# A change to a kernel

A Trainium2 kernel in Tile for eight cores. Each change is traced through the code before it is run; then its result is given, and at the end why.

## The inputs

From the reference program:

~~~python
kernel_name = 'mk_conv_seq_d2_conv_nchw64_d6ac4a'
~~~

The reference program's inputs, by name, type and shape, before any split over the cores:

~~~text
x: bfloat16 [8, 64, 256, 256]
L0_conv_gauss_kernel: bfloat16 [9, 9]
L0_conv_w1: bfloat16 [64, 32]
L0_conv_b1: bfloat16 [32]
L0_conv_w2: bfloat16 [32, 1]
L0_conv_b2: bfloat16 [1]
L1_conv_Ws: bfloat16 [9, 64]
L1_conv_bs: bfloat16 [9]
L1_conv_W1: bfloat16 [12, 64]
L1_conv_b1: bfloat16 [12]
L1_conv_W2: bfloat16 [576, 12]
L1_conv_b2: bfloat16 [576]
L1_conv_std_ch: bfloat16 [576]
L1_conv_Wc: bfloat16 [64, 64, 3, 3]
L1_conv_bc: bfloat16 [64]
~~~

## The kernel

This version passes the check below. Parts that the changes do not touch are left out, as marked.

~~~python
import numpy as np
import ml_dtypes
import concourse.bass as bass
import concourse.tile as tile
from concourse import mybir
from concourse.libnrt import (
    PhysicalAddress,
    get_dma_mask_from_physical,
    logical_to_physical_core_id,
)
BF = mybir.dt.bfloat16
F32 = mybir.dt.float32
ALU = mybir.AluOpType
ACT = mybir.ActivationFunctionType
PSUM = bass.MemoryType.PSUM
C = 64
H = 256
W = 256
HID = 32
# ... lines 20 to 26 stand in the diff
LOW_ON_ACT = (3,)
SLOT_MODE = "ADPDPDPDA"
LOAD_AHEAD = 14
NX, NY = 17, 5
def input_shard_spec():
    return {"x": (("core_a", "core_b", "hbm"), None, None, None)}
# ... lines 33 to 40 left out
def _constants():
# ... lines 42 to 61 left out
    blocks = (p[:, None] // 32 == np.arange(4)[None, :]) * 1.0
    bfc = np.concatenate([ident, ones_row, sw, rb, blocks], axis=1)
    avg = np.zeros((128, 128))
    avg[p[:, None] % 64 == p[None, :] % 64] = 0.5
    fc = np.concatenate([avg, tapmask], axis=1)
    return bfc.astype(ml_dtypes.bfloat16), fc.astype(np.float32)
def kernel(tc: tile.TileContext, ins: dict, outs: list) -> None:
    nc = tc.nc
    V, S, G, PE, SP = nc.vector, nc.scalar, nc.gpsimd, nc.tensor, nc.sync
    x = ins["x"]
    out = outs[0]
    bfc_np, fc_np = _constants()
    bfc_d = nc.inline_tensor(bfc_np, name="bfc")
    fc_d = nc.inline_tensor(fc_np, name="fc")
    td = nc.dram_tensor("td", [23 * 24], BF)
    a_d = [nc.dram_tensor(f"a_d{g}", [2, 16, 512], BF) for g in range(5)]
    rz_d = [nc.dram_tensor(f"rz_d{i}", [2, 2048], BF) for i in range(NBAND)]
    enh_d = nc.dram_tensor("enh_d", [C, H, W], BF)
    land = nc.dram_tensor("land", [7, C, H * W], BF)
    npiece = len(PIECES)
    with tc.tile_pool(name="const", bufs=1) as cp:
        bfc = cp.tile(list(bfc_np.shape), BF, name="bfc")
        fc = cp.tile(list(fc_np.shape), F32, name="fcc")
        ident = bfc[:, 0:128]
        onesw = bfc[:, 128:287]
        sw = bfc[:, 287:411]
        rb = bfc[:, 411 : 411 + 896].rearrange("p (g m)->p g m", g=7)
        blocks = bfc[:, 1307:1311]
        avg = fc[:, 0:128]
        tapmask = fc[:, 128:137]
        stats = cp.tile([128, 4 * NBAND, 6], F32, name="stats")
        xrt = [cp.tile([128, 20, W], BF, name=f"xr{k}") for k in range(2)]
        xfirst = [
            xrt[u // 2][:].rearrange("p r w->p (r w)")[:, 2322 * (u % 2) : 2322 * (u % 2) + 2322]
            .rearrange("p (r w)->p r w", w=258)
            for u in range(EARLY)
        ]
        w = {}
        env = locals()
        env["prepare"] = lambda: _prepare(tc, ins, cp, env)
        _stage_a(tc, ins, cp, env)
        with tc.collective(
            replica_groups=[list(range(8))], shared_outs=[land[:, :, :]], sems=npiece
        ) as cc:
            _stage_b(tc, ins, outs, cp, cc, env)
def _prepare(tc, ins, cp, env):
    nc = tc.nc
    V, G, PE = (_InOrder(tc, e) for e in (nc.vector, nc.gpsimd, nc.tensor))
    tapmask, ident = env["tapmask"], env["ident"]
    w = env["w"]
# ... lines 112 to 117 left out
    ):
        w[name] = cp.tile(shape, dt, name=name)
    G.dma_start(out=w["bsr"][:], in_=bass.AP(ins["L1_conv_bs"], 0, [[0, 128], [1, 9]]))
    G.dma_start(out=w["wcn"][:], in_=ins["L1_conv_Wc"][:, :, :, :].rearrange("o c y x->o (c y x)"))
    G.dma_start(out=w["w1t"][:], in_=ins["L1_conv_W1"][:, :].rearrange("m c->c m"))
    G.dma_start(out=w["b1r"][:], in_=bass.AP(ins["L1_conv_b1"], 0, [[0, 128], [1, 12]]))
    for s in range(2):
        ps = slice(64 * s, 64 * s + 64)
        G.dma_start(out=w["wst"][ps, :], in_=ins["L1_conv_Ws"][:, :].rearrange("k c->c k"))
        G.dma_start(out=w["bcb"][ps, :], in_=ins["L1_conv_bc"][:].unsqueeze(1))
        G.dma_start(
            out=w["w2r"][ps].rearrange("c t m->c (t m)"),
            in_=ins["L1_conv_W2"][:, :].rearrange("(c t) m->c (t m)", t=9),
        )
        G.dma_start(out=w["b2r"][ps, :], in_=ins["L1_conv_b2"][:].rearrange("(c t)->c t", t=9))
        G.dma_start(out=w["sdr"][ps, :], in_=ins["L1_conv_std_ch"][:].rearrange("(c t)->c t", t=9))
    def layout(ptp):
        wst, wm, wsb, bsr, bsm, bsd, bsc, wcn, wc, bct, bcb, twice = (
            w[k] for k in ("wst", "wm", "wsb", "bsr", "bsm", "bsd", "bsc", "wcn", "wc", "bct", "bcb", "twice")
        )
        V.tensor_copy(bct[:], bcb[:])
        V.reduce_sum(wm[:], wst[:], axis=mybir.AxisListType.X)
        V.tensor_scalar(out=wm[:], in0=wm[:], scalar1=1.0 / 9, scalar2=None, op0=ALU.mult)
        V.memset(wsb[:], 0.0)
        for s in range(2):
            ps = slice(64 * s, 64 * s + 64)
            V.tensor_scalar(
                out=wsb[ps, 32 * s : 32 * s + 9], in0=wst[ps, :],
                scalar1=wm[ps, 0:1], scalar2=None, op0=ALU.subtract,
            )
        V.reduce_sum(bsm[:], bsr[:], axis=mybir.AxisListType.X)
        V.tensor_scalar(out=bsm[:], in0=bsm[:], scalar1=1.0 / 9, scalar2=None, op0=ALU.mult)
        V.tensor_scalar(out=bsd[:], in0=bsr[:], scalar1=bsm[:, 0:1], scalar2=None, op0=ALU.subtract)
        V.tensor_tensor(out=bsd[:], in0=bsd[:], in1=tapmask, op=ALU.mult)
        V.reduce_sum(bsc[:], bsd[:], axis=mybir.AxisListType.X)
        V.tensor_copy(twice[0:64, :], ident[0:64, 0:64])
        V.tensor_copy(twice[64:128, :], ident[64:128, 64:128])
        V.memset(wc[:], 0.0)
        wcv = wcn[:].rearrange("o (c t)->o c t", t=9)
        pw = ptp.tile([128, 14, 64], BF, name="pw", tag="pt")
        for t in range(9):
            for s in range(2):
                PE.transpose(
                    pw[64 * s : 64 * s + 64, t, :], wcv[:, :, t], ident[0:64, 0:64], tile_position=(0, 64 * s)
                )
        V.tensor_copy(wc[64:128, 0:3, 0:64], pw[64:128, 3:6, :])
        V.tensor_copy(wc[0:64, 3:6, 64:128], pw[0:64, 3:6, :])
        V.tensor_copy(wc[0:64, 0:3, 0:64], pw[0:64, 0:3, :])
        V.tensor_copy(wc[64:128, 0:3, 64:128], pw[64:128, 0:3, :])
        V.tensor_copy(wc[0:64, 3:6, 0:64], pw[0:64, 6:9, :])
        V.tensor_copy(wc[64:128, 3:6, 64:128], pw[64:128, 6:9, :])
    return layout
def _stage_a(tc, ins, cp, env):
    nc = tc.nc
    V, S, G, PE = (_InOrder(tc, e) for e in (nc.vector, nc.scalar, nc.gpsimd, nc.tensor))
    SP = _InOrder(tc, nc.sync)
    x = ins["x"]
    bfc, fc, ident, onesw, stats = (env[k] for k in ("bfc", "fc", "ident", "onesw", "stats"))
    td, a_d, rz_d, enh_d = (env[k] for k in ("td", "a_d", "rz_d", "enh_d"))
    with (
        tc.tile_pool(name="a1", bufs=1) as p1,
        tc.tile_pool(name="a2", bufs=2) as p2,
        tc.tile_pool(name="pk", bufs=1, space=PSUM) as pk,
        tc.tile_pool(name="pt", bufs=2, space=PSUM) as ptp,
        tc.tile_pool(name="pl", bufs=4, space=PSUM) as plp,
        tc.tile_pool(name="pz", bufs=1, space=PSUM) as pzp,
    ):
        xs = p1.tile([128, 33, 136, 8], BF, name="xs")
        xrt, xfirst = env["xrt"], env["xfirst"]
        def load_x(m, queue):
            xr = xrt[m % 2]
            o = 4 if m == 0 else 0
            n = 20 if m in (0, 7) else 16
            r0 = 16 * m
            for b in range(2):
                lo, hi = r0, r0 + 16
                if m == 0 and b == 1:
                    lo -= 4
                if m == 7 and b == 0:
                    hi += 4
                i0 = o - (r0 - lo)
                queue.dma_start(
                    out=xr[64 * b : 64 * b + 64, i0 : i0 + hi - lo, :],
                    in_=x[0, :, b * 128 + lo : b * 128 + hi, :],
                )
            if m == 0:
                G.memset(xr[0:64, 0:4, :], 0.0)
            if m == 7:
                G.memset(xr[64:128, 16:20, :], 0.0)
            return xr, o, n
# ... lines 208 to 250 stand in the diff
        def strips(m, e):
            xr, o, n = chunks[m]
            d0 = 0 if m == 0 else 16 * m + 4
            v = xr[:, 0:n, 4:252].rearrange("p r (k d)->p k r d", d=8)
            e.tensor_copy(xs[:, 1:32, d0 : d0 + n, :], v)
            e.tensor_copy(xs[:, 0, d0 : d0 + n, 4:8], xr[:, 0:n, 0:4])
            e.tensor_copy(xs[:, 32, d0 : d0 + n, 0:4], xr[:, 0:n, 252:256])
        hss = {}
        def kmap_hidden(g, jj, e=S, early=False):
            m = 2 * g + jj // 4
            xr, o, n = chunks[m]
            hp = (plp if early else pk).tile([128, 512], F32, name="hp", tag="lp" if early else "hp")
            for q in range(2):
                r = o + 4 * (jj % 4) + 2 * q
                PE.matmul(
                    hp[64 * q : 64 * q + 64, :], w1b[:], xr[:, r : r + 2, :],
                    start=True, stop=True, tile_position=(0, 64 * q),
                )
            hs = p2.tile([128, 512], BF, name="hs", bufs=9)
            if e is S:
                S.activation(hs[:], hp[:], ACT.Relu, bias=b1f[:, 0:1], scale=1.0)
            else:
                V.tensor_scalar(
                    out=hs[:], in0=hp[:], scalar1=b1f[:, 0:1], scalar2=0.0, op0=ALU.add, op1=ALU.max
                )
            hss[(g, jj)] = hs
        def kmap_sum(g, jjs):
            ksp = pk.tile([128, 128], F32, name="ksp", tag="hp")
            for jj in jjs:
                hs = hss.pop((g, jj))
                for ch in range(4):
                    off = 110 - 32 * ch - 2 * jj
                    PE.matmul(
                        ksp[:], w2w[:, off : off + 128], hs[:, 128 * ch : 128 * ch + 128],
# ... lines 285 to 287 left out
            S.activation(t0[:], ksp[:], ACT.Relu, bias=b2f[:, 0:1], scale=20.0)
            t1 = p1.tile([128, 128], F32, name="t1")
            S.activation(t1[:], t0[:], ACT.Square, bias=onec[:, 0:1], scale=1.0)
            return t1
        def kmap_out(t1, kg):
            t2 = p1.tile([128, 128], F32, name="t2")
            V.reciprocal(t2[:], t1[:])
            at = p1.tile([128, 128], BF, name="at")
            V.tensor_scalar(out=at[:], in0=t2[:], scalar1=-4.5, scalar2=None, op0=ALU.mult)
            SP.dma_start(
# ... lines 298 to 305 stand in the diff
                    in_=bass.AP(a_d[i // 2 if i < 4 else i // 4 + 1], b * 8192 + (i % 4) * 2048, [[0, 128], [1, 2048]]),
                )
                abs_[(i, b)] = ab
        def exponents(i, b):
            bt = p2.tile([128, 2, 32, 64], BF, name="bt", bufs=5)
            av = abs_.pop((i, b))[:].rearrange("p (r j c)->p j r c", r=8, j=32)
            for side in range(2):
                gv = gm[:, side, :].rearrange("p (r c)->p r c", r=8).unsqueeze(1)
                bv = bt[:, side, :, :].rearrange("p j (r c)->p j r c", r=8)
                V.tensor_tensor(
                    out=bv, in0=av, in1=gv.to_broadcast([128, 32, 8, 8]), op=ALU.mult
                )
            bts[(i, b)] = bt
        def exps(i, b):
            S.activation(bts[(i, b)][:], bts[(i, b)][:], ACT.Exp)
        def sums(i):
            zp = pzp.tile([128, 64], F32, name="zp")
            zps[i] = zp
            for j in range(32):
                for side in range(2):
                    for b in range(2):
                        PE.matmul(
                            zp[64 * b : 64 * b + 64, :], onesw[:, 63 - j : 127 - j],
                            bts[(i, b)][:, side, j, :],
                            start=(j == 0 and side == 0), stop=(j == 31 and side == 1),
                            tile_position=(0, 64 * b),
                        )
        def inverse_sums(i):
            rz = p2.tile([128, 64], BF, name="rz")
            with nc.allow_low_precision("weights are bf16"):
                V.reciprocal(rz[:], zps.pop(i)[:])
            for b in range(2):
                SP.dma_start(
# ... lines 339 to 341 left out
            for b in range(2):
                SP.dma_start(
                    out=rzb[64 * b : 64 * b + 64, :],
                    in_=bass.AP(rz_d[i], 2048 * b, [[0, 64], [1, 2048]]),
# ... lines 346 to 348 left out
        def turn(i, e):
# ... lines 350 to 352 left out
            pt = ptp.tile([128, 7, 128], BF, name="pt")
# ... lines 354 to 359 left out
            if e in ON_ACT:
                S.copy(xts[i][:, k0 : k0 + n, :], pt[:, 0:n, :])
            else:
                V.tensor_copy(xts[i][:, k0 : k0 + n, :], pt[:, 0:n, :])
        def lows(i, cidx):
# ... lines 365 to 367 left out
            for jj in range(8):
                j = 8 * cidx + jj
                for side in range(2):
                    for b in range(2):
                        PE.matmul(
                            lp[64 * b : 64 * b + 64, 64 * jj : 64 * jj + 64],
                            xt[:, j + side, 64 * b : 64 * b + 64],
                            bts[(i, b)][:, side, j, :],
                            start=side == 0, stop=side == 1,
                            tile_position=(0, 64 * b),
                        )
        def take_low(i, cidx):
            if cidx == 0:
                ts[i] = p2.tile([128, 2048], BF, name="t", bufs=2)
            e = S.copy if cidx in LOW_ON_ACT or i == NBAND - 1 else V.tensor_copy
            e(ts[i][:, 512 * cidx : 512 * cidx + 512], lps.pop((i, cidx))[:])
        def divide(i, e=G):
            t = ts[i]
            e.tensor_tensor(out=t[:], in0=t[:], in1=rzbs.pop(i)[:], op=ALU.mult)
        def add_x(i, engines=(G, G)):
            t = ts.pop(i)
# ... lines 389 to 392 left out
            for h, e in enumerate(engines):
                e.tensor_tensor(
# ... lines 395 to 397 left out
                    op=ALU.add,
                )
        def store(i):
            G.dma_start(
                out=enh_d[:, :, :].rearrange("c (b r) w->b c (r w)", b=2)[:, :, 2048 * i : 2048 * i + 2048],
                in_=enhs[i][:].rearrange("p r w->p (r w)"),
            )
        def statistics(i):
            ef = enhs.pop(i)[:].rearrange("p r w->p (r w)")
            for q in range(4):
# ... lines 408 to 436 stand in the diff
            nxt = i + 1 < NBAND
            if i in (1, 2):
                chunks[i + 3] = load_x(i + 3, SP)
            elif i in (5, 7):
                chunks[(i + 7) // 2] = load_x((i + 7) // 2, SP)
# ... lines 442 to 445 left out
            if nxt:
                exps(i + 1, 0)
                exponents(i + 1, 1)
            if kmap is not None:
                kmap_out(kmap, (i + 2) // 4 + 1)
                kmap = None
# ... lines 452 to 467 stand in the diff
            lows(i, 2)
            lows(i, 3)
            for cidx in range(2):
                take_low(i, cidx)
            if nxt:
# ... lines 473 to 478 stand in the diff
                take_low(i, cidx)
            if closes is not None:
# ... lines 481 to 498 stand in the diff
                        SP.dma_start(
# ... lines 500 to 509 stand in the diff
        store(i)
        statistics(i)
def _stage_b(tc, ins, outs, cp, cc, env):
    nc = tc.nc
    V, S, G, PE, SP = nc.vector, nc.scalar, nc.gpsimd, nc.tensor, nc.sync
    bfc, fc, ident, sw, rb, avg, tapmask, stats = (
        env[k] for k in ("bfc", "fc", "ident", "sw", "rb", "avg", "tapmask", "stats")
    )
    enh_d, land, out = env["enh_d"], env["land"], outs[0]
    npiece = env["npiece"]
    with (
        tc.tile_pool(name="b1", bufs=1) as p1,
        tc.tile_pool(name="bf", bufs=16) as pf,
        tc.tile_pool(name="b2", bufs=3) as p2,
    ):
        w = env["w"]
# ... lines 526 to 528 left out
        G, PE, V, S = (_InOrder(tc, e) for e in (nc.gpsimd, nc.tensor, nc.vector, nc.scalar))
# ... lines 530 to 533 left out
        with (
            tc.tile_pool(name="pm", bufs=2, space=PSUM) as pmp,
            tc.tile_pool(name="ps", bufs=1, space=PSUM) as psp,
            tc.tile_pool(name="pf", bufs=2, space=PSUM) as pfp,
        ):
            xbuf = env["xfirst"] + [p1.tile([128, 9, 258], BF, name=f"xu{i}")[:] for i in range(EARLY, NX)]
            ybuf = [p1.tile([128, 5, 258], BF, name=f"y{i}") for i in range(NY)]
            for i in range(EARLY, NX):
                G.memset(xbuf[i][:, :, 0:258:257], 0.0)
            for i in range(NY):
                G.memset(ybuf[i][:, :, 0:258:257], 0.0)
# ... lines 545 to 550 stand in the diff
                last = u == NUNIT - 1
                nr = 3 if last else 9
                xt = xbuf[u % NX]
                xu[u] = xt
                if u < EARLY:
                    return
                if last:
                    G.memset(xt[:, 0:nr, :], 0.0)
                for s in range(2):
                    lo, hi = 8 * u - 2 + s, 8 * u - 2 + s + nr
                    a, b = max(lo, 0), min(hi, H)
                    SP.dma_start(
                        out=xt[64 * s : 64 * s + 64, a - lo : b - lo, 1:257], in_=enh_d[:, a:b, :]
                    )
            def normalise(u, e=V):
                xt = xu[u]
                def norm(ps, r0, r1):
                    e.tensor_scalar(
                        out=xt[ps, r0:r1, 1:257], in0=xt[ps, r0:r1, 1:257],
                        scalar1=rstd[ps, 0:1], scalar2=nb[ps, 0:1], op0=ALU.mult, op1=ALU.add,
                    )
                if u == 0:
                    norm(slice(0, 128), 2, 9)
                    norm(slice(64, 128), 1, 2)
                elif u == NUNIT - 1:
                    norm(slice(0, 128), 0, 1)
                    norm(slice(0, 64), 1, 2)
                else:
                    norm(slice(0, 128), 0, 9)
            def dims(u):
                return (1, 256) if u == NUNIT - 1 else (2, 512)
            def xrows(u, r0, n):
                return xu[u][:, r0 : r0 + 2 * n - 1 : 2, :]
# ... lines 584 to 590 stand in the diff
                        xrows(u, 4 * q + 1, n // 256)[:, :, 1:257],
                        start=True, stop=True, tile_position=(0, 64 * q),
                    )
                f = pf.tile([128, 512], BF, name="f")
                fs[u] = f
                S.activation(f[0:np_, 0:n], fp[0:np_, 0:n], ACT.Identity, bias=bsc[0:np_, 0:1], scale=1.0)
                sq = p2.tile([128, 512], BF, name="sq", bufs=8)
# ... lines 598 to 604 stand in the diff
                    sq = ssq.pop(u)
                    for c in range(n // 128):
                        end = max(v for v in us if dims(v)[1] > 128 * c)
                        mm(
                            ss[32 * c : 32 * c + 32, :], sw[0:np_, 60 - 4 * ug : 92 - 4 * ug],
                            sq[0:np_, 128 * c : 128 * c + 128],
                            start=ug == 0, stop=u == end, tile_position=(0, 32 * c),
# ... lines 612 to 640 stand in the diff
                    return [(u, k, sl) for k, sl in enumerate(SLOTS)]
                return [(u, k, ("1", k)) for k in range(9)]
            pts = {}
            def spread(slot):
                u, k, sl = slot
                nq, n = dims(u)
# ... lines 647 to 656 left out
                else:
                    t = 6 + sl[1] if sl[0] == "S" else sl[1]
                    for q in range(nq):
# ... lines 660 to 662 left out
                    xv = xrows(u, dy, nq * n // 256)[:, :, dx : dx + 256].rearrange("p (q a) w->p q a w", q=nq)
                    n0 = nq
# ... lines 665 to 669 left out
                if mode == "D":
                    V.tensor_tensor(out=pv(pt), in0=pv(mp), in1=xv, op=ALU.mult)
                else:
                    mt = p2.tile([128, 2, 512], BF, name="mt", bufs=5)
                    S.copy(mt[:, 0:n0, 0:n], mp[:, 0:n0, 0:n])
                    if mode == "P":
                        G.tensor_tensor(out=pv(pt), in0=pv(mt), in1=xv, op=ALU.mult)
                    else:
                        return lambda: V.tensor_tensor(out=pv(pt), in0=pv(mt), in1=xv, op=ALU.mult)
            def add_up(slot):
                u, k, sl = slot
                nq, n = dims(u)
# ... lines 682 to 684 left out
                sp, pt = sps[u], pts.pop((u, k))
                if sl[0] == "P":
                    q = sl[2]
                    mine = [j for j in order if SLOTS[j][0] == "S" or SLOTS[j][2] == q]
# ... lines 689 to 691 left out
                else:
                    for q in range(nq):
                        mine = [j for j in order if sl[0] == "1" or SLOTS[j][0] == "S" or SLOTS[j][2] == q]
                        mm(sp[:, q, 0:n], ident, pt[:, q, 0:n], start=k == mine[0], stop=k == mine[-1])
                if k == order[-1]:
                    leaky(u)
            def leaky(u):
                nq, n = dims(u)
                sp = sps.pop(u)
                y = ybuf[u % NY]
                ys[u] = y
# ... lines 703 to 723 stand in the diff
                if u == first[pi] and h == 0 and e == 0:
# ... lines 725 to 731 stand in the diff
                        c_[:], wc[:, 3 * e + kx, :], y[:, 2 * h + e : 2 * h + e + 2, kx : kx + 256],
                        start=e == 0 and kx == 0, stop=e == 1 and kx == 2,
                    )
                if e == 0:
                    return
                ot = ots[pi]
                a = 4 * (u - first[pi]) + 2 * h
                ct = p2.tile([128, 2, 256], BF, name="ct")
                S.activation(ct[:], c_[:], ACT.Identity, bias=bct[:, 0:1], scale=1.0)
                G.tensor_tensor(
                    out=ot[:, a : a + 2, :], in0=ct[:], in1=xrows(u, 4 * h + 2, 2)[:, :, 1:257], op=ALU.add
# ... lines 743 to 745 left out
            def ship(pi):
                r0, r1 = 8 * first[pi], 8 * first[pi + 1]
                npair = (r1 - r0) // 2
                ot = ots.pop(pi)
                for arm in tc.SwitchCoreId([mybir.EngineType.Pool, mybir.EngineType.SP], n=128):
                    lg = arm.logical
                    r = lg % 8
                    if r == 0:
                        if pi == 0:
                            cc.wait_entry_barrier(synchronizes=[land[:, :, :]])
                        for s in range(2):
                            SP.dma_start(
                                out=out[0, :, r0:r1, :].rearrange("c (a b) w->b c a w", b=2)[s],
                                in_=ot[64 * s : 64 * s + 64, 0:npair, :],
# ... lines 760 to 762 left out
                        SP.dma_start(
# ... lines 764 to 766 left out
                    else:
                        dst = logical_to_physical_core_id(lg - r, arm.node_id_4, trn_type="TRN2")
                        pa = PhysicalAddress.from_phys(dst)
                        cc.remote_dma(
                            land[r - 1, :, W * r0 : W * r1].rearrange("c (a b w)->b c a w", b=2, w=W),
                            ot[:, 0:npair, :].rearrange("p a w->p (a w)"),
# ... lines 773 to 777 left out
            groups, u0 = [], 0
            for g in GROUPS:
                groups.append(list(range(u0, u0 + g)))
                u0 += g
            assert u0 == NUNIT
            for u in range(min(NUNIT, LOAD_AHEAD)):
# ... lines 784 to 789 left out
            V.scalar_tensor_tensor(
                out=m2[:, 1:2], in0=mv[:, 0:1], scalar=mv[:, 0:1], in1=mv[:, 1:2], op0=ALU.mult, op1=ALU.add
# ... lines 792 to 797 left out
            V.scalar_tensor_tensor(
                out=var[:], in0=ms[:, 0:1], scalar=ms[:, 0:1], in1=ms[:, 1:2], op0=ALU.mult, op1=ALU.subtract
            )
            V.tensor_scalar(out=var[:], in0=var[:], scalar1=0.0, scalar2=-1.0, op0=ALU.min, op1=ALU.mult)
            V.tensor_scalar(out=var[:], in0=var[:], scalar1=1e-5, scalar2=None, op0=ALU.add)
            S.activation(var[:], var[:], ACT.Sqrt)
            V.reciprocal(rstd[:], var[:])
            V.scalar_tensor_tensor(
                out=nb[:], in0=ms[:, 0:1], scalar=-1.0, in1=rstd[:], op0=ALU.mult, op1=ALU.mult
            )
            normalise(0)
            filt(0)
            normalise(2, G)
            normalise(3, G)
            pooled = p1.tile([128, 1], F32, name="pooled")
            V.scalar_tensor_tensor(
                out=pooled[:], in0=ms[:, 0:1], scalar=rstd[:, 0:1], in1=nb[:], op0=ALU.mult, op1=ALU.add
            )
            pob = p1.tile([64, 128], BF, name="pob")
            V.tensor_copy(pob[:], pooled[0:64, :].to_broadcast([64, 128]))
            hb = pmp.tile([128, 2, 512], F32, name="mp")
            PE.matmul(hb[:, 0, 0:12], pob[:], w1t[:], start=True, stop=True)
            normalise(1)
            filt(1)
            hv = p1.tile([128, 12], F32, name="hv")
            V.tensor_tensor(out=hv[:], in0=hb[:, 0, 0:12], in1=b1r[:], op=ALU.add)
            V.tensor_scalar(out=hv[:], in0=hv[:], scalar1=0.0, scalar2=None, op0=ALU.max)
            pr = p1.tile([128, 9, 12], F32, name="pr")
            V.tensor_tensor(out=pr[:], in0=w2r[:], in1=hv[:].unsqueeze(1).to_broadcast([128, 9, 12]), op=ALU.mult)
            cf = p1.tile([128, 9], F32, name="cf")
            V.reduce_sum(cf[:], pr[:], axis=X_)
            V.tensor_tensor(out=cf[:], in0=cf[:], in1=b2r[:], op=ALU.add)
            cm = p1.tile([128, 1], F32, name="cm")
            V.reduce_sum(cm[:], cf[:], axis=X_)
            V.tensor_scalar(out=cm[:], in0=cm[:], scalar1=1.0 / 9, scalar2=None, op0=ALU.mult)
            V.tensor_scalar(out=cf[:], in0=cf[:], scalar1=cm[:, 0:1], scalar2=None, op0=ALU.subtract)
            c2 = p1.tile([128, 9], F32, name="c2")
            V.tensor_tensor(out=c2[:], in0=cf[:], in1=cf[:], op=ALU.mult)
# ... lines 836 to 841 stand in the diff
                out=cf[:], in0=cf[:], scalar=cv[:, 0:1], in1=sdr[:], op0=ALU.mult, op1=ALU.mult
            )
            cq = p1.tile([128, 4, 32], BF, name="cq")
            V.tensor_copy(cq[:, :, 0:9], cf[:].unsqueeze(1).to_broadcast([128, 4, 9]))
            ctq = pmp.tile([128, 2048], BF, name="ctq", tag="mp")
            PE.transpose(ctq[:, 0:128], cq[:].rearrange("p a t->p (a t)"), ident)
            ce = p1.tile([128, 2, 2, 32], BF, name="ce")
            G.memset(ce[:], 0.0)
# ... lines 850 to 855 stand in the diff
                out=mselp[:].rearrange("p d (e c)->p d e c", e=2),
                in0=ctq[:, 0:128].rearrange("p (e c)->p e c", e=2).unsqueeze(1).to_broadcast([128, 3, 2, 64]),
                in1=tapmask[:, 0:6].rearrange("p (e d)->p d e", d=3).unsqueeze(3).to_broadcast([128, 3, 2, 64]),
                op=ALU.mult,
# ... lines 860 to 869 stand in the diff
                )
# ... lines 871 to 876 stand in the diff
                    load(u + LOAD_AHEAD)
                gi = group_of[u]
                g = groups[gi]
                todo, closes = [], False
                if gi + 1 < len(groups):
                    nx = groups[gi + 1]
                    k = u - g[0] + 1
                    goal = nx[0] + (len(nx) if k >= len(g) - 1 else -(-len(nx) * k // (len(g) - 1)))
# ... lines 885 to 892 stand in the diff
                    work.append((1, lambda: scale_filters(u + 1)))
                work += [(1, lambda v=v: filt(v)) for v in todo]
                if closes:
                    work.append((len(nx), lambda: square_sum(nx)))
                if later:
                    work.append((1, lambda: scale_filters(u + 1)))
                convs_ = [(3, lambda it=(u - 2, h, e): conv(*it)) for h in range(2) for e in range(2) if u >= 2]
                while convs_ or work:
                    if convs_:
                        queue.append(convs_.pop(0))
                    if work:
                        queue.append(work.pop(0))
            def take(batches_left):
                goal = sum(wt for wt, _ in queue) / max(1, batches_left)
                got = 0
                while queue and got + queue[0][0] / 2 <= goal + 0.01:
                    wt, f = queue.pop(0)
                    got += wt
                    f()
            def drain():
                while queue:
                    queue.pop(0)[1]()
            allslots = [s for u in range(NUNIT) for s in slots_of(u)]
            batches = [allslots[i : i + 2] for i in range(0, len(allslots), 2)]
            due = {}
            for b, batch in enumerate(batches):
                for u, k, _ in batch:
                    due[(u, k)] = b + (2 if SLOT_MODE[k] == "P" else 1)
            orders = {u: sorted(range(9), key=lambda k: (due[(u, k)], k)) for u in range(NUNIT)}
            started = -1
            waiting = []
            for b, batch in enumerate(batches):
                products = []
                for slot in batch:
# ... lines 927 to 936 stand in the diff
                ready = [w for w in waiting if w[0] <= b]
                waiting = [w for w in waiting if w[0] > b]
                older = min((w[1][0] for w in ready), default=0)
                for w in ready:
                    if w[1][0] == older:
                        add_up(w[1])
                take((9 * (u + 1) - 2 * b) // 2)
                for w in ready:
                    if w[1][0] != older:
# ... lines 946 to 951 stand in the diff
                    conv(NUNIT - 2, h, e)
~~~

## The check

Each version is built for the chip and then run in the instruction-level simulator with its race detector on. The run must end, and the outputs must be finite and agree with the reference within bounds. A version can fail by a data race, a semaphore race, a deadlock, NaN or inf, wrong values, a read of memory that it has not written, or a refusal by the build. The simulator fills memory that was never written with NaN and refuses most reads of bytes that still belong to an earlier tile. Tile gives a tile its slot at its first write; tiles of one tag take their slots in the order in which the code first writes them, while other ready work may be reordered; a deadlock over slots is found when the kernel is built. The race detector takes semaphore waits and drains, with what follows from them, as order. Queue order serves between TensorE's matmuls and transposes, except in the row-tile case below; on another engine it does not order a compute instruction's write after an earlier compute instruction's read, whatever the distance. It also counts as data races, when nothing orders them, two engines on one PSUM bank and 32-partition quadrant, reads included; two matmuls from different row tiles of one tiling mode into one bank and quadrant; and two Pool instructions in which different Q7 cores both read or both write the same 16 partitions, the cores being counted from each operand's start partition. A wait on an engine's compute instruction covers its earlier compute instructions. Most reads of SBUF or PSUM bytes last written under another tensor's name are refused, padding included.

## Change 1, to the kernel above

~~~diff
--- before.py
+++ after.py
@@ -20,7 +20,7 @@
 STD_SPATIAL = 1.4142135623730951 / 3
 NBAND = 16
 NUNIT = 33
-GROUPS = [4, 4, 6, 6, 6, 7]
+GROUPS = [2, 2, 4, 6, 6, 6, 7]
 PIECES = [2] * 14 + [1] * 4
 EARLY = 4
 ON_ACT = (1, 3, 4)
@@ -208,43 +208,36 @@
         warm = p1.tile([128, 1], F32, name="warm")
         G.memset(warm[:], 0.0)
         S.activation(warm[:], warm[:], ACT.Exp)
+        w1s = p1.tile([128, 32], BF, name="w1s")
+        b1t = p1.tile([128, 1], BF, name="b1t")
+        w2s = p1.tile([128, 1], BF, name="w2s")
+        b2t = p1.tile([128, 1], BF, name="b2t")
+        S.dma_start(out=w1s[:], in_=bass.AP(ins["L0_conv_w1"], 0, [[0, 2], [32, 64], [1, 32]]))
+        S.dma_start(out=b1t[:], in_=bass.AP(ins["L0_conv_b1"], 0, [[0, 4], [1, 32], [1, 1]]))
         chunks = {0: load_x(0, SP)}
+        S.dma_start(out=w2s[:], in_=bass.AP(ins["L0_conv_w2"], 0, [[0, 4], [1, 32], [1, 1]]))
+        S.dma_start(out=b2t[:], in_=bass.AP(ins["L0_conv_b2"], 0, [[0, 128], [1, 1]]))
+        chunks[1] = load_x(1, SP)
         tt = p1.tile([23, 24], BF, name="tt")
         V.memset(tt[:], 1e30)
         G.dma_start(out=tt[7:16, 7:16], in_=ins["L0_conv_gauss_kernel"][:, :])
         G.dma_start(out=td[:].rearrange("(a b)->a b", a=23), in_=tt[:])
+        S.dma_start(out=bfc[:], in_=env["bfc_d"][:, :])
+        gw = p1.tile([128, 192], BF, name="gw")
+        G.dma_start(out=gw[:, 0:184], in_=bass.AP(td, 0, [[24, 16], [1, 8], [1, 184]]))
+        G.dma_start(out=fc[:], in_=env["fc_d"][:, :])
         w1b = p1.tile([128, 64], BF, name="w1b")
         V.memset(w1b[:], 0.0)
         w2w = p1.tile([128, 238], BF, name="w2w")
         V.memset(w2w[:], 0.0)
-        b1t = p1.tile([128, 1], BF, name="b1t")
-        b2t = p1.tile([128, 1], BF, name="b2t")
+        onec = p1.tile([128, 1], F32, name="onec")
+        V.memset(onec[:], 1.0)
         for b in range(2):
-            S.dma_start(out=w1b[64 * b : 64 * b + 64, 32 * b : 32 * b + 32], in_=ins["L0_conv_w1"][:, :])
-        S.dma_start(out=b1t[:], in_=bass.AP(ins["L0_conv_b1"], 0, [[0, 4], [1, 32], [1, 1]]))
-        for g in range(4):
-            q, b = g // 2, g % 2
-            S.dma_start(
-                out=w2w[32 * g : 32 * g + 32, 110 + 16 * b + q : 111 + 16 * b + q],
-                in_=ins["L0_conv_w2"][:, :],
-            )
-        S.dma_start(out=b2t[:], in_=bass.AP(ins["L0_conv_b2"], 0, [[0, 128], [1, 1]]))
-        chunks[1] = load_x(1, S)
-        SP.dma_start(out=bfc[:], in_=env["bfc_d"][:, :])
-        grev = p1.tile([128, 2, 64], BF, name="grev")
-        for r in range(8):
-            for side, queue in enumerate((G, SP)):
-                queue.dma_start(
-                    out=grev[:, side, 8 * r : 8 * r + 8],
-                    in_=bass.AP(td, 24 * r + 8 * side, [[24, 16], [1, 8], [1, 8]]),
-                )
-        S.dma_start(out=fc[:], in_=env["fc_d"][:, :])
+            ps = slice(64 * b, 64 * b + 64)
+            V.tensor_copy(w1b[ps, 32 * b : 32 * b + 32], w1s[ps, :])
         b1f = p1.tile([128, 1], F32, name="b1f")
         V.tensor_copy(b1f[:], b1t[:])
         b2f = p1.tile([128, 1], F32, name="b2f")
-        V.tensor_scalar(out=b2f[:], in0=b2t[:], scalar1=20.0, scalar2=None, op0=ALU.mult)
-        onec = p1.tile([128, 1], F32, name="onec")
-        V.memset(onec[:], 1.0)
         gm = p1.tile([128, 2, 64], BF, name="gm")
         G.memset(xs[:, 0, :, 0:4], 0.0)
         G.memset(xs[:, 32, :, 4:8], 0.0)
@@ -298,8 +291,8 @@
                 out=a_d[kg][:, :, :].rearrange("b j (h n)->h (b j) n", h=4), in_=at[:]
             )
         bts, zps, rzbs, abs_, xts, lps, ts, enhs = ({} for _ in range(8))
-        def load_a(i):
-            for b in range(2):
+        def load_a(i, halves=(0, 1)):
+            for b in halves:
                 ab = p2.tile([128, 2048], BF, name="ab", bufs=3)
                 SP.dma_start(
                     out=ab[:],
@@ -408,29 +401,41 @@
                 V.bn_stats(stats[:, 4 * i + q, :], ef[:, 512 * q : 512 * q + 512])
         for jj in range(4):
             kmap_hidden(0, jj, e=(S, V)[jj % 2], early=True)
+        for g in range(4):
+            q, b = g // 2, g % 2
+            ps, col = slice(32 * g, 32 * g + 32), 110 + 16 * b + q
+            V.tensor_copy(w2w[ps, col : col + 1], w2s[ps, :])
+        V.tensor_scalar(out=b2f[:], in0=b2t[:], scalar1=20.0, scalar2=None, op0=ALU.mult)
         kmap_out(kmap_sum(0, range(4)), 0)
         load_a(0)
         for jj in range(4, 8):
             kmap_hidden(0, jj, early=True)
         strips(0, V)
-        V.tensor_copy(gm[:], grev[:, :, ::-1])
+        gv = gw[:].rearrange("p (r c)->p r c", c=24)
+        for side in range(2):
+            V.tensor_copy(
+                gm[:, side, :].rearrange("p (r c)->p r c", c=8),
+                gv[:, :, 8 * side : 8 * side + 8][:, ::-1, ::-1],
+            )
         kmap_out(kmap_sum(0, range(4, 8)), 1)
+        load_a(1, (0,))
         chunks[2] = load_x(2, SP)
-        load_a(1)
+        load_a(1, (1,))
         layout = env["prepare"]()
         for e in range(5):
             turn(0, e)
         for b in range(2):
             exponents(0, b)
             exps(0, b)
+        exponents(1, 0)
         strips(1, V)
         chunks[3] = load_x(3, SP)
         for jj in range(4):
             kmap_hidden(1, jj, e=V, early=True)
-        exponents(1, 0)
         strips(2, G)
         strips(3, G)
         sums(0)
+        layout(ptp)
         items = [(1, jj) for jj in range(4, 8)] + [(g, jj) for g in (2, 3) for jj in range(8)]
         kmap = None
         for i in range(NBAND):
@@ -452,16 +457,19 @@
             if i + 2 < NBAND:
                 load_a(i + 2)
             closes = None
-            for it in items[:2]:
-                kmap_hidden(*it)
-                if it[1] == 7:
-                    closes = it[0]
-            del items[:2]
+            def hide():
+                nonlocal closes
+                if items:
+                    it = items.pop(0)
+                    kmap_hidden(*it)
+                    if it[1] == 7:
+                        closes = it[0]
             if nxt:
                 turn(i + 1, 0)
                 turn(i + 1, 1)
             lows(i, 0)
             lows(i, 1)
+            hide()
             if nxt:
                 turn(i + 1, 2)
             inverse_sums(i)
@@ -473,6 +481,8 @@
                 exps(i + 1, 1)
                 turn(i + 1, 3)
                 turn(i + 1, 4)
+            if i < 10:
+                hide()
             if i + 2 < NBAND:
                 exponents(i + 2, 0)
             for cidx in range(2, 4):
@@ -481,18 +491,16 @@
                 kmap = kmap_sum(closes, range(8))
             if nxt and i > 1:
                 statistics(i - 2)
-            if i == 1:
-                layout(ptp)
             if nxt:
                 sums(i + 1)
             if i in (4, 6, 8, 10):
                 strips(i // 2 + 2, G)
-            if i == 12:
+            if i == 10:
                 for u in range(EARLY):
                     G.memset(xfirst[u][:, :, 0:258:257], 0.0)
                 G.memset(xfirst[0][:, 0:2, :], 0.0)
-            if i == 13:
-                for u in range(EARLY):
+            if i in (11, 12):
+                for u in (2 * i - 22, 2 * i - 21):
                     for s in range(2):
                         lo, hi = 8 * u - 2 + s, 8 * u + 7 + s
                         a = max(lo, 0)
@@ -500,10 +508,10 @@
                             out=xfirst[u][64 * s : 64 * s + 64, a - lo : hi - lo, 1:257], in_=enh_d[:, a:hi, :]
                         )
         i = NBAND - 1
+        statistics(i - 2)
         divide(i - 1, V)
         add_x(i - 1, (G, V))
         store(i - 1)
-        statistics(i - 2)
         statistics(i - 1)
         divide(i, V)
         add_x(i, (V, V))
@@ -545,6 +553,16 @@
             first = np.cumsum([0] + PIECES).tolist()
             piece_of = {u: pi for pi in range(npiece) for u in range(first[pi], first[pi + 1])}
             xu, fs, sfn_of, ys, ots, sps, ssq = {}, {}, {}, {}, {}, {}, {}
+            rp_use = []
+            def pf_tile(*a, **k):
+                while rp_use and rp_use[0] in on_vector:
+                    vector_step()
+                rp_use.clear()
+                return pfp.tile(*a, **k)
+            on_vector = []
+            def vector_step(n=1):
+                for _ in range(min(n, len(on_vector))):
+                    on_vector.pop(0)()
             def mm(*a, **k):
                 return PE.matmul(*a, **k)
             def load(u):
@@ -584,7 +602,7 @@
             def filt(u):
                 nq, n = dims(u)
                 np_ = 64 * nq
-                fp = pfp.tile([128, 512], F32, name="fp", tag="fp")
+                fp = pf_tile([128, 512], F32, name="fp", tag="fp")
                 for q in range(nq):
                     mm(
                         fp[64 * q : 64 * q + 64, 0:n], wsb[:],
@@ -598,7 +616,7 @@
                 S.activation(sq[0:np_, 0:n], fp[0:np_, 0:n], ACT.Square, bias=bsc[0:np_, 0:1], scale=1.0)
                 ssq[u] = sq
             def square_sum(us):
-                ss = pfp.tile([128, 128], F32, name="ss", tag="fp")
+                ss = pf_tile([128, 128], F32, name="ss", tag="fp")
                 for ug, u in enumerate(us):
                     nq, n = dims(u)
                     np_ = 64 * nq
@@ -612,29 +630,36 @@
                         )
                 sd = p1.tile([128, 128], F32, name="sd")
                 S.activation(sd[:], ss[:], ACT.Sqrt)
-                V.tensor_scalar(
-                    out=sd[:], in0=sd[:], scalar1=1.0 / STD_SPATIAL, scalar2=1e-10 / STD_SPATIAL,
-                    op0=ALU.mult, op1=ALU.add,
-                )
                 rc = p1.tile([128, 128], BF, name="rc")
-                with nc.allow_low_precision("bf16 filters"):
-                    V.reciprocal(rc[:], sd[:])
                 rs = p2.tile([128, 512], BF, name="rs", bufs=2)
-                V.tensor_tensor(
-                    out=rs[:].rearrange("p (b n)->p b n", b=4),
-                    in0=rc[:].unsqueeze(1).to_broadcast([128, 4, 128]),
-                    in1=env["blocks"].unsqueeze(2).to_broadcast([128, 4, 128]), op=ALU.mult,
-                )
+                def inverse():
+                    V.tensor_scalar(
+                        out=sd[:], in0=sd[:], scalar1=1.0 / STD_SPATIAL, scalar2=1e-10 / STD_SPATIAL,
+                        op0=ALU.mult, op1=ALU.add,
+                    )
+                    with nc.allow_low_precision("bf16 filters"):
+                        V.reciprocal(rc[:], sd[:])
+                def spread_out():
+                    V.tensor_tensor(
+                        out=rs[:].rearrange("p (b n)->p b n", b=4),
+                        in0=rc[:].unsqueeze(1).to_broadcast([128, 4, 128]),
+                        in1=env["blocks"].unsqueeze(2).to_broadcast([128, 4, 128]), op=ALU.mult,
+                    )
+                on_vector.append(inverse)
+                on_vector.append(spread_out)
                 for v in us:
                     sfn_of[v] = (rs, v - us[0])
             def scale_filters(u):
                 nq, n = dims(u)
                 np_ = 64 * nq
                 rs, ug = sfn_of[u]
-                rp = pfp.tile([128, 512], F32, name="rp", tag="fp")
+                rp = pf_tile([128, 512], F32, name="rp", tag="fp")
                 mm(rp[:, 0:n], rb[:, ug, :], rs[:, 0:n], start=True, stop=True)
                 f = fs[u]
-                V.tensor_tensor(out=f[0:np_, 0:n], in0=f[0:np_, 0:n], in1=rp[0:np_, 0:n], op=ALU.mult)
+                def apply():
+                    V.tensor_tensor(out=f[0:np_, 0:n], in0=f[0:np_, 0:n], in1=rp[0:np_, 0:n], op=ALU.mult)
+                on_vector.append(apply)
+                rp_use.append(apply)
             SLOTS = [("P", 0, 0), ("P", 0, 1), ("P", 1, 0), ("P", 1, 1), ("P", 2, 0), ("P", 2, 1), ("S", 0), ("S", 1), ("S", 2)]
             def slots_of(u):
                 if u < NUNIT - 1:
@@ -703,21 +728,24 @@
                 sb = p2.tile([128, 2, 512], BF, name="sb", bufs=2)
                 S.copy(sb[:, 0:nq, 0:n], sp[:, 0:nq, 0:n])
                 lk = p2.tile([128, 2, 512], BF, name="lk", bufs=2)
-                V.tensor_scalar(
-                    out=lk[:, 0:nq, 0:n], in0=sb[:, 0:nq, 0:n], scalar1=0.1, scalar2=None, op0=ALU.mult
-                )
                 npair = 4 if nq == 2 else 1
-                V.tensor_tensor(
-                    out=y[:, 0:npair, 1:257],
-                    in0=sb[:, 0:nq, 0:n].rearrange("p q (a w)->p (q a) w", w=256),
-                    in1=lk[:, 0:nq, 0:n].rearrange("p q (a w)->p (q a) w", w=256), op=ALU.max,
-                )
-                if u == 0:
-                    V.memset(y[0:64, 0, :], 0.0)
-                if u == NUNIT - 1:
-                    V.memset(y[64:128, 0, :], 0.0)
-                if u > 0:
-                    V.tensor_copy(ys[u - 1][:, 4, :], y[:, 0, :])
+                before = ys.get(u - 1)
+                def rest():
+                    V.tensor_scalar(
+                        out=lk[:, 0:nq, 0:n], in0=sb[:, 0:nq, 0:n], scalar1=0.1, scalar2=None, op0=ALU.mult
+                    )
+                    V.tensor_tensor(
+                        out=y[:, 0:npair, 1:257],
+                        in0=sb[:, 0:nq, 0:n].rearrange("p q (a w)->p (q a) w", w=256),
+                        in1=lk[:, 0:nq, 0:n].rearrange("p q (a w)->p (q a) w", w=256), op=ALU.max,
+                    )
+                    if u == 0:
+                        V.memset(y[0:64, 0, :], 0.0)
+                    if u == NUNIT - 1:
+                        V.memset(y[64:128, 0, :], 0.0)
+                    if u > 0:
+                        V.tensor_copy(before[:, 4, :], y[:, 0, :])
+                on_vector.append(rest)
             convs = {}
             def conv(u, h, e):
                 pi = piece_of[u]
@@ -725,7 +753,7 @@
                     ots[pi] = p2.tile([128, 8, 256], BF, name="ot")
                 y = ys[u]
                 if e == 0:
-                    convs[(u, h)] = pfp.tile([128, 2, 256], F32, name="cp", tag="fp")
+                    convs[(u, h)] = pf_tile([128, 2, 256], F32, name="cp", tag="fp")
                 c_ = convs[(u, h)]
                 for kx in range(3):
                     mm(
@@ -836,6 +864,9 @@
             cv = p1.tile([128, 1], F32, name="cv")
             V.reduce_sum(cv[:], c2[:], axis=X_)
             S.activation(cv[:], cv[:], ACT.Sqrt, scale=1.0 / 8)
+            square_sum(groups[0])
+            vector_step(2)
+            scale_filters(0)
             V.tensor_scalar(out=cv[:], in0=cv[:], scalar1=1e-10, scalar2=None, op0=ALU.add)
             V.reciprocal(cv[:], cv[:])
             V.scalar_tensor_tensor(
@@ -850,6 +881,7 @@
             for s in range(2):
                 ps = slice(64 * s, 64 * s + 64)
                 V.tensor_copy(ce[ps, :, s, 0:9], cf[ps, :].unsqueeze(1).to_broadcast([64, 2, 9]))
+            vector_step()
             ctp = pmp.tile([128, 2048], BF, name="ctp", tag="mp")
             PE.transpose(ctp[:, 0:128], ce[:].rearrange("p q s t->p (q s t)"), ident)
             V.tensor_tensor(
@@ -860,10 +892,6 @@
             )
             cts = p1.tile([128, 128], BF, name="cts")
             V.tensor_copy(cts[:], ctp[:, 0:128])
-            for u in groups[0][2:]:
-                filt(u)
-            square_sum(groups[0])
-            scale_filters(0)
             for t in (6, 7, 8, 0, 1, 2, 3, 4, 5):
                 G.tensor_scalar(
                     out=msel[:, t, :], in0=cts[:], scalar1=tapmask[:, t : t + 1], scalar2=None, op0=ALU.mult
@@ -871,6 +899,7 @@
             queue = []
             group_of = {u: gi for gi, g in enumerate(groups) for u in g}
             nfilt = len(groups[0])
+            nnorm = EARLY
             def window(u):
                 nonlocal nfilt
                 if u + LOAD_AHEAD < NUNIT:
@@ -885,8 +914,10 @@
                     todo = list(range(nfilt, max(goal, nfilt)))
                     nfilt = max(goal, nfilt)
                     closes = bool(todo) and nfilt == nx[0] + len(nx)
-                for v in todo:
-                    normalise(v)
+                nonlocal nnorm
+                for v in range(nnorm, min(nnorm + 2, u + 10, NUNIT)):
+                    on_vector.append(lambda v=v: normalise(v))
+                    nnorm = v + 1
                 later = u + 1 < NUNIT and sfn_of.get(u + 1) is None
                 work = []
                 if u + 1 < NUNIT and not later:
@@ -927,10 +958,12 @@
                     u = slot[0]
                     if u > started:
                         drain()
+                        vector_step(len(on_vector))
                         started = u
                         window(u)
                     products.append(spread(slot))
                     waiting.append((due[slot[:2]], slot))
+                vector_step(1 if len(on_vector) < 4 else 2)
                 for product in products:
                     if product is not None:
                         product()
@@ -946,6 +979,7 @@
                         add_up(w[1])
             for w in waiting:
                 add_up(w[1])
+            vector_step(len(on_vector))
             drain()
             for h in range(2):
                 for e in range(2):
~~~

### Trace

1. The diff in order.
 - `GROUPS` becomes `[2, 2, 4, 6, 6, 6, 7]`.
 - Setup: new tiles `w1s`, `w2s` and `gw` (replacing `grev`); the loads of `bfc`, `fc` and x chunk 1 change queue, and V copies replace direct DMAs into `w1b` and `w2w`.
 - `load_a` takes `halves`; the `w2w` and `b2f` writes move later; `gm` is built from `gw`; `exponents(1, 0)` and `layout(ptp)` move earlier.
 - `hide()` splits the two hidden maps of a band; the `xfirst` memsets go to band 10 and its loads to bands 11 and 12; `statistics(i - 2)` moves at the end.
 - Stage b: `on_vector` defers V work, `pf_tile` guards tag "fp", and prologue and window are reordered.

2. `gw`. Partition 8a+b receives `td[24a+b : 24a+b+184]`; the largest index is 24·15+7+183 = 550, inside 552. Are the unwritten columns 184..191 read? `gv` takes 24r+8·side+c, at most 168+8+7 = 183. Both reversals together equal the old reversal of 64 elements. Every byte read is written under the name `gw`.

3. Weights. `w1s` repeats the 64×32 matrix over two halves, and each `tensor_copy` keeps its partitions. `w2s` repeats 32 values four times; columns are 110+16b+q as before. The `w2w` copies and `b2f` precede `kmap_sum(0, range(4))`, their first reader, and follow the memset. SBUF grows by 128 bytes for `gw` against `grev` plus two tiles of at most 64 bytes: a small growth.

4. `load_a`. Tag "ab" has 3 slots: (0,0), (0,1), (1,0), then (1,1) must wait for `exponents(0, 0)`. Could SP block that forever? `exponents(0, 0)` needs `gm` and a load issued earlier on SP, so no cycle. Band 1 reads `a_d[0]`, stored by the first `kmap_out`.

5. `layout` early. Its weights and biases come from DMAs issued in `env["prepare"]()`, and tile dependencies carry the waits. `pw` follows the five tiles of `turn(0, e)` in tag "pt"; those are emptied by copies already written, and `pw` by the V copies inside `layout`. No slot waits on later code.

6. `hide()`. There are 20 items and two calls in each of bands 0..9, so all go. Item (1,7) is the fourth, in band 1, so `closes` is set before `kmap_sum(closes, ...)`. Chunk 4 arrives at band 1 and is first used at band 2; chunk 6 at 5, used at 6; chunk 7 at 7, used at 8. At most eight `hs` tiles of a group are held against 9 slots.

7. `xfirst` shares the `xrt` tiles. Does the band-10 memset destroy a chunk still needed? Hidden items end at band 9, `strips(6)` ran at 8, and `strips(7, G)` stands just above the memset in band 10. The loads at 11 (units 0, 1) and 12 (2, 3) need at most row 31 of `enh_d`, bands 0..3, stored long before. Rows 0:2 of unit 0 are cleared first.

8. Prologue. `square_sum([0, 1])` queues `inverse` and `spread_out`; `vector_step(2)` writes `rs` before `scale_filters(0)` reads it. Its `apply` leaves by the later `vector_step()`, before any `spread`. `filt(0)` and `filt(1)` came earlier.

9. Is `normalise(v)` always emitted before `filt(v)`? A new unit does `drain()`, then `vector_step(len(on_vector))`, then `window(u)`. Units 0..3 are ready. Window 0 filters 2, 3 and queues 4, 5; window 1 queues 6, 7; window 2 filters 4..7. Window 4 filters 8, 9, with 11 ready. From window 5 the limit is `u + 10`, so window u finds units up to u+8: window 8 filters 14, 15 with 16 ready; window 22 filters 29, 30 with exactly 30 ready; window 24 filters 32 with 32 ready. The group sizes add to 33.

10. Can `scale_filters(u + 1)` read `rs` before `spread_out`? A group's sum closes at k = len−1, its neighbour's last unit but one (u = 0, 2, 6, 12, 18, 24). The next window starts after all V work, and the first `scale_filters` on that `rs` comes there. `later` is therefore false throughout. A group of two gives a divisor of 1.

11. Tag "fp" has 2 slots. Could a new tile be placed while an older `rp` has its reader unwritten? `while rp_use and rp_use[0] in on_vector` emits that reader first. Between the two halves of a `conv`, the queue puts one work item, so an open `cp` plus one other fills two slots; the other's readers are written before the next tile.

12. `rest` also fills row 4 of the previous `y`, which `conv(u - 2, 1, 1)` reads as rows 3, 4. Does it come first?
 - Even u: the last slot of u−1 is due at the window's first batch B, before `take`. With one `scale_filters` (weight 13, four takes), the last conv comes at B+3; `rest` leaves at B+1.
 - u = 2 (weight 21): two normalises queue, one leaves at B, then `rest` and `apply` join. At B+1 the second leaves, and `filt(4)` forces `rest` and `apply` through `pf_tile`. The last conv comes at B+2.
 - u = 6 follows that pattern; at 24 the last conv waits for B+3.
 - Odd u: `rest` is queued at B+1 and leaves by B+2; with weight 13 over five takes the last conv falls at B+3.
 - u = 32: four convs, one a take, the last at B+3. The final `vector_step(len(on_vector))` precedes the convs of unit 31.

13. Buffers under deferral. `sb` and `lk` have 2 slots, and each `rest` is out before the next window. `sd` and `rc` have one, but sums are at least two windows apart. `apply` for u+1 is out before `spread` of u+1. `statistics(13)`, 14, 15 finish in order.

14. The riskiest access is row 4 of `y`, closed by the one or two V steps per batch together with `pf_tile`; the normalise at window 22 is exact but sufficient. No fault follows from the printed lines, so the forecast is that the version passes, with left-out lines and the exact space total as residual risk.

Verdict before the run: it passes the check (chance of passing: 85 in 100).

### Result

The version passed the check.

## Why change 1 passed

A near version deadlocked:

~~~text
concourse.bass_interp.DeadlockException: Deadlock detected!
Tile fp_6496 (needed by I-6497, InstMatmult from kernel.py::39) is waiting for a slot of tag 'fp' (without tag= or offset=, a tile's tag is its name) of pool 'pf' (bufs=2); all of that tag's slots are held by cp_6475, rp_6442.
If the tiles on a line above must be live at the same time, raise bufs= for their tag or give some of them another tag.
Core 0, ins I-6498, InstMatmult from kernel.py::39 deadlocked waiting for instruction I-6497, InstMatmult from kernel.py::39 to start in instruction I-6498
[cut]
~~~

From that version to this one:

~~~diff
--- before.py
+++ after.py
@@ -554,4 +554,10 @@
             piece_of = {u: pi for pi in range(npiece) for u in range(first[pi], first[pi + 1])}
             xu, fs, sfn_of, ys, ots, sps, ssq = {}, {}, {}, {}, {}, {}, {}
+            rp_use = []
+            def pf_tile(*a, **k):
+                while rp_use and rp_use[0] in on_vector:
+                    vector_step()
+                rp_use.clear()
+                return pfp.tile(*a, **k)
             on_vector = []
             def vector_step(n=1):
@@ -597,5 +603,5 @@
                 nq, n = dims(u)
                 np_ = 64 * nq
-                fp = pfp.tile([128, 512], F32, name="fp", tag="fp")
+                fp = pf_tile([128, 512], F32, name="fp", tag="fp")
                 for q in range(nq):
                     mm(
@@ -611,5 +617,5 @@
                 ssq[u] = sq
             def square_sum(us):
-                ss = pfp.tile([128, 128], F32, name="ss", tag="fp")
+                ss = pf_tile([128, 128], F32, name="ss", tag="fp")
                 for ug, u in enumerate(us):
                     nq, n = dims(u)
@@ -648,12 +654,11 @@
                 np_ = 64 * nq
                 rs, ug = sfn_of[u]
-                rp = pfp.tile([128, 512], F32, name="rp", tag="fp")
+                rp = pf_tile([128, 512], F32, name="rp", tag="fp")
                 mm(rp[:, 0:n], rb[:, ug, :], rs[:, 0:n], start=True, stop=True)
                 f = fs[u]
-                on_vector.append(
-                    lambda: V.tensor_tensor(
-                        out=f[0:np_, 0:n], in0=f[0:np_, 0:n], in1=rp[0:np_, 0:n], op=ALU.mult
-                    )
-                )
+                def apply():
+                    V.tensor_tensor(out=f[0:np_, 0:n], in0=f[0:np_, 0:n], in1=rp[0:np_, 0:n], op=ALU.mult)
+                on_vector.append(apply)
+                rp_use.append(apply)
             SLOTS = [("P", 0, 0), ("P", 0, 1), ("P", 1, 0), ("P", 1, 1), ("P", 2, 0), ("P", 2, 1), ("S", 0), ("S", 1), ("S", 2)]
             def slots_of(u):
@@ -749,5 +754,5 @@
                 y = ys[u]
                 if e == 0:
-                    convs[(u, h)] = pfp.tile([128, 2, 256], F32, name="cp", tag="fp")
+                    convs[(u, h)] = pf_tile([128, 2, 256], F32, name="cp", tag="fp")
                 c_ = convs[(u, h)]
                 for kx in range(3):
~~~

The place where this could most easily have broken is tag "fp", two slots shared by `fp`, `ss`, `rp` and `cp`. Deferring V work moved `rp`'s only reader, the multiply in `apply`, into `on_vector`.

The near version lacked `pf_tile`. Its message shows `fp_6496` waiting while `cp_6475` and `rp_6442` hold both slots. The open `cp` needs its `e == 1` matmuls, which the queue issues on TensorE after that `fp`. The cut message does not print the other half of the cycle, but the code gives it. In window 2 V takes `normalise(8)`, `normalise(9)` and `rest`, one a batch, so without the guard the reader of `rp` is still in `on_vector` when `filt(5)` asks for a tile. V receives it a batch later, behind a product that needs a TensorE result written after the stuck matmul.

The passing version breaks it with `while rp_use and rp_use[0] in on_vector: vector_step()`, run before every new "fp" tile: `apply` is then written before any later tile needs the slot. The rule, from the code and the message: of the tiles that hold the slots, at least one must have a releasing reader that does not depend on the write that wants a slot, or on work queued behind it. `fp` and `ss` have their readers written at once by S, so only `rp` needed the guard. The deadlock is over Tile slots, so it says nothing about a chip.

The trace in hindsight. The forecast was right. Step 11 decided it: it named the two slots, the open `cp`, and the guard that emits the reader of `rp`. The result settles its question.

Step 12, "u = 6 follows that pattern": false in detail. Window 6 queues one normalise (15), which leaves at B, and `rest` leaves at B+1 by `vector_step`, unforced; the last conv is still at B+2.

Step 13, "sums are at least two windows apart": the prologue sum and window 0's are not; `vector_step(2)` protects that pair.

Step 14 ranks row 4 of `y` as riskiest, but the near run broke at step 11's place.

The other counts hold: 550 of 552, 20 items, weights 13 and 21. The space total rests on left-out lines.

To carry over. When a change defers the reader of a tile in a small shared tag, check that the reader is written before the next tile of that tag is requested, counting any tile still open across the deferral.
